# A change to a kernel

A Trainium2 kernel in raw Bass. Each change is traced through the code before it is run; then its result is given, and at the end why.

## The inputs

From the reference program:

~~~python
kernel_name = 'mk_cond_seq_d4_seqx_r8_1734e7'
~~~

The reference program's inputs, by name, type and shape:

~~~text
x: float32 [64, 32, 256]
itok_B_17_1546: int32 [64]
itok_B_1_2: int32 [64]
_lenS: int32 [64]
L0_cond_Wq: float32 [256, 256]
L0_cond_Wk: float32 [256, 256]
L0_cond_Wv: float32 [256, 256]
L0_cond_Wp: float32 [256, 256]
L0_cond_bp: float32 [256]
L0_cond_cW1: float32 [256, 1024]
L0_cond_cb1: float32 [1024]
L0_cond_cW2: float32 [1024, 256]
L0_cond_cb2: float32 [256]
L0_cond_mW1: float32 [512, 1024]
L0_cond_mb1: float32 [1024]
L0_cond_mW2: float32 [1024, 256]
L0_cond_mb2: float32 [256]
L1_cond_W_down: float32 [3, 256, 128]
L1_cond_b_down: float32 [3, 128]
L1_cond_W_up: float32 [3, 128, 256]
L1_cond_b_up: float32 [3, 256]
L1_cond_gamma: float32 [3, 256]
L1_cond_beta: float32 [3, 256]
L2_cond_W_down: float32 [3, 256, 128]
L2_cond_b_down: float32 [3, 128]
L2_cond_W_up: float32 [3, 128, 256]
L2_cond_b_up: float32 [3, 256]
L2_cond_ln_w: float32 [3, 256]
L2_cond_ln_b: float32 [3, 256]
L3_cond_W_down: float32 [3, 256, 128]
L3_cond_b_down: float32 [3, 128]
L3_cond_W_up: float32 [3, 128, 256]
L3_cond_b_up: float32 [3, 256]
L3_cond_ln_w: float32 [3, 256]
L3_cond_ln_b: float32 [3, 256]
~~~

## The kernel

This version passes the check below. Parts that the changes do not touch are left out, as marked.

~~~python
from contextlib import ExitStack
import concourse.bass as bass
from concourse import mybir
F32 = mybir.dt.float32
F32R = mybir.dt.float32r
I32 = mybir.dt.int32
ALU = mybir.AluOpType
ACT = mybir.ActivationFunctionType
AX = mybir.AxisListType
P = 128
B, T, V = 64, 32, 256
H = 4 * V
KD = 128
ROLES, LAYERS = 3, 3
VB = V // P
HB = H // P
Q = P // T
GT = 4
GR = GT * P
GB = GT * Q
NG = B // GB
# ... lines 22 to 26 left out
MIXED = (4, 5)
# ... lines 28 to 31 left out
SLOTS = 4
# ... lines 33 to 40 left out
EARLY = 3
AW = 2 * V + 1
def build(nc, x, codes, roles, Wq, Wk, Wv, Wp, bp, cW1, cb1, cW2, cb2, mW1, mb1, mW2, mb2, adapters, out):
    x_rows = x.rearrange("b t v -> (b t) v")
    out_rows = out.rearrange("b t v -> (b t) v")
    with ExitStack() as ctx:
        def sb(name, shape, dt=F32, scope=ctx):
            return scope.enter_context(nc.sbuf_tensor(name, shape, dt))
        def sem(name):
            return ctx.enter_context(nc.semaphore(name))
        bank = [ctx.enter_context(nc.psum_tensor(f"bank{i}", [P, GR], F32)) for i in range(8)]
        ident = sb("ident", [P, P])
# ... lines 53 to 111 left out
        class Slot:
            def __init__(self, n):
# ... lines 114 to 121 left out
                self.w_in = [sem(f"adapter_w_in{n}_{k}") for k in range(2)]
                self.rows_in = sem(f"adapter_rows_in{n}")
# ... lines 124 to 128 left out
                self.stored = sem(f"stored{n}")
# ... lines 130 to 143 left out
        class Last:
            def __init__(self, n, sum_bank, turn_bank):
# ... lines 146 to 167 left out
                self.stored = sem(f"last_stored{n}")
        last = [Last(n, bank[n], bank[(4, 6)[n]]) for n in range(len(LAST))]
        first_y = [bank[0], bank[1]]
# ... lines 171 to 212 left out
        x_in = [sem(f"x_in{g}") for g in range(NG)]
        first_rows_in = [sem(f"first_rows_in{t}") for t in range(GT)]
        half_turned = sem("half_turned")
        half_xT_ready = sem("half_xT_ready")
        half_y_done = sem("half_y_done")
# ... lines 218 to 231 left out
        at_hi_ready = sem("at_hi_ready")
# ... lines 233 to 236 left out
        h_lo_ready = sem("h_lo_ready")
        h_used = sem("h_used")
        cms_copied = sem("cms_copied")
        cms_hi_ready = sem("cms_hi_ready")
        cms_lo_ready = sem("cms_lo_ready")
# ... lines 242 to 249 stand in the diff
        def mm3(pe, o, w_hi_ap, w_lo_ap, r_hi_ap, r_lo_ap, first, last):
            pe.matmul(o, w_hi_ap, r_hi_ap, start=first, stop=False)
            pe.matmul(o, w_lo_ap, r_hi_ap, start=False, stop=False)
            return pe.matmul(o, w_hi_ap, r_lo_ap, start=False, stop=last)
        def linked(engine, counter, base):
# ... lines 255 to 260 left out
        def quarter(q):
            return slice(q * T, (q + 1) * T)
# ... lines 263 to 267 left out
        for n in range(HB - 2):
            core += [("D", n), ("H", n + 2)]
        core += [("D", HB - 2), ("Ha", HB), ("D", HB - 1), ("C", 0), ("Ha", HB + 1), ("Hb", HB), ("Hb", HB + 1)]
        for n in range(HB, 2 * HB - 2):
            core += [("D", n), ("H", n + 2)]
        core += [("D", 2 * HB - 2), ("D", 2 * HB - 1), ("F", 0)]
        ATTENTION = {0: {("H", 10): ("X", 2), ("H", 11): ("Y", 2), ("H", 13): ("S", 2), ("H", 14): ("P", 2),
                         ("H", 15): ("Z", 2)},
                     1: {("H", 2): ("A", 2), ("H", 3): ("B", 2), ("H", 4): ("X", 3), ("H", 5): ("Y", 3),
                         ("H", 6): ("S", 3), ("H", 7): ("P", 3), ("H", 11): ("Z", 3), ("H", 14): ("A", 3),
                         ("H", 15): ("B", 3)}}
        CHUNK_AT = {("H", n): n + 2 for n in range(2, 8)}
        SPOT = {step: n for n, step in enumerate(
            [("H", n) for n in range(2, HB)] + [("Ha", HB + 1)] + [("H", n) for n in range(HB + 2, 2 * HB)] +
            [("D", 2 * HB - 2)])}
        HALF = {step: n for n, step in enumerate(
            [("D", n) for n in range(1, HB - 1)] + [("Hb", HB + 1)] + [("D", n) for n in range(HB + 1, 2 * HB - 2)])}
        def turns(wave, spot):
            return [(w, spot - i) for i, w in enumerate(WAVES.get(wave, ()))]
        def ups(wave, spot):
            return [(w, at // 4) for w, at in turns(wave, spot) if at % 4 == 1 and 0 <= at // 4 < LAYERS]
        def downs(wave, spot):
            return [(w, at // 4) for w, at in turns(wave, spot) if at % 4 == 0 and 0 <= at // 4 < LAYERS]
        def norms(wave, spot):
            return [(w, at // 4) for w, at in turns(wave, spot) if at % 4 == 2 and 0 <= at // 4 < LAYERS]
        def starts(wave, spot):
# ... lines 294 to 303 stand in the diff
                for kind, w, layer in ([("U", *u) for u in ups(wave, spot)] + [("D", *d) for d in downs(wave, spot)] +
# ... lines 305 to 314 stand in the diff
        def slot_of(w):
            return slots[w % SLOTS]
        def w_loads(w, layer):
            return sum(1 for v in range(w % SLOTS, w + 1, SLOTS) if v not in MIXED for n in range(LAYERS)
                       if item(v, n) % 2 == item(w, layer) % 2 and (v < w or n <= layer))
        def row_loads(w, layer):
            return sum((WIN if v in MIXED else 1) * (2 if n == 0 else 1) for v in range(w % SLOTS, w + 1, SLOTS)
                       for n in range(LAYERS) if v < w or n <= layer)
        def batch_w(w, layer, q):
            return slot_of(w).w[:, q, :] if q < 2 else mixed_w[MIXED.index(w)][:, q - 2, :]
        def window_w(w, layer):
            return slot_of(w).w[:, item(w, layer) % 2, :]
        def w_is_in(engine, w, layer):
            if w in MIXED:
                engine.wait_ge(mixed_in[MIXED.index(w)], 16 * WIN * (layer + 1))
            else:
                engine.wait_ge(slot_of(w).w_in[item(w, layer) % 2], 16 * w_loads(w, layer))
        def x1_needed(w):
            return PRIMED + VB * next(n + 1 for n, (first, rows) in enumerate(GROUPS) if (w + 1) * P <= first + rows)
        def result_banks(g, n):
            first = 4 if GROUPS[g][0] >= AHEAD * GR and n < HB else 2
            return bank[first:first + VB]
        def columns(w):
            return slice(w * P, (w + 1) * P)
        def role_col(w):
            return w if w < MIXED[0] else w - len(MIXED) + MIXED_BATCHES
        def store_batches(engine, of_last, quarters):
            tail, n = last[of_last], ROLE_COLS + WIN * of_last
            places = [engine.value_load(role_table[0:1, n + q:n + q + 1], min_val=0, max_val=B - 1) for q in quarters]
            def go():
                engine.wait_ge(tail.x_ready, LAYERS + 1)
                for q, place in zip(quarters, places):
                    engine.dma_start(out[bass.ds(place, 1), :, :].rearrange("b t v -> (b t) v"), tail.x[quarter(q), :])\
                        .then_inc(tail.stored, 16)
# ... lines 349 to 351 left out
        def _(sp):
# ... lines 353 to 356 left out
                sp.dma_start(bias_rows[at:at + n, :], b.rearrange("(j p) -> j p", p=P)).then_inc(bias_in, 16)
            n = 0
            for w, k in ((cW1, 1), (cW2, 4), (mW1, 1), (mW2, 4)):
                rows = w.rearrange("(c k p) m -> c p k m", k=k, p=P)
                for c in range(rows.shape[0]):
# ... lines 362 to 367 stand in the diff
                    sp.dma_start(stage[:, n % STAGES, :].rearrange("p (k m) -> p k m", k=k), rows[c])\
                        .then_inc(stage_in[n % STAGES], 16)
                    n += 1
            assert n == NCHUNK
            for layer, (wd, bd, wu, bu, gamma, beta) in enumerate(adapters):
# ... lines 373 to 418 left out
            def window_weights(w, layer):
                slot, k = slot_of(w), item(w, layer)
                if layer == 0:
                    roles_of[w] = ([role(MIXED[0] + WIN * MIXED.index(w) + q) for q in range(WIN)] if w in MIXED
                                   else [role(role_col(w))])
                if w in MIXED:
                    if layer == 0:
                        sp.wait_ge(at_done, VB * NG)
                        sp.wait_ge(slot.x_ready, k)
                    else:
                        sp.wait_ge(filled[6], use["U", w, layer - 1] + 1)
                    for q in range(WIN):
                        load_w(batch_w(w, layer, q), roles_of[w][q], layer, mixed_in[MIXED.index(w)])
                else:
                    if k >= 2:
                        sp.wait_ge(slot.x_ready, k if w - SLOTS in MIXED and layer == 0 else k - 1)
                    load_w(slot.w[:, k % 2, :], roles_of[w][0], layer, slot.w_in[k % 2])
            def window_rows(w, layer):
                slot, k = slot_of(w), item(w, layer)
                if k >= 1:
                    sp.wait_ge(slot.x_ready, k)
                flat = slot.rows[:, :, :].rearrange("p n v -> p (n v)")
                if w in MIXED:
# ... lines 442 to 449 left out
            def last_weights():
                sp.wait_ge(h_used, PRIMED + 2 * HB * (NM - 1) + HB)
# ... lines 452 to 474 left out
            for tail in last:
                sp.wait_ge(tail.stored, 16 * WIN)
        @block.gpsimd
        def _(pool):
# ... lines 479 to 484 left out
            pool.memset(ident[:, :], 0.0).then_inc(consts_zero, 1)
# ... lines 486 to 499 left out
            def gather(g):
                for t in range(GT):
                    pool.indirect_dma_start(out=attention(g).xr[:, t, :], out_offset=None, in_=x_rows,
                                            in_offset=bass.IndirectOffsetOnAxis(ap=row_idx[:, g * GT + t:g * GT + t + 1],
                                                                                axis=0))\
                        .then_inc(x_in[g] if g else first_rows_in[t], 16)
            def store(x_tile, w, counter):
                pool.indirect_dma_start(out=out_rows, out_offset=bass.IndirectOffsetOnAxis(ap=row_idx[:, w:w + 1], axis=0),
                                        in_=x_tile[:, :], in_offset=None,
                                        bounds_check=B * T - 1, oob_is_err=False).then_inc(counter, 16)
# ... lines 510 to 512 left out
            pool.tensor_tensor(brow[:, 0, :], brow[:, 0, :], brow[:, 1, :], ALU.add).then_inc(brow_summed, 1)
# ... lines 514 to 516 left out
            def before(wave, spot):
                for w, layer in norms(wave, spot):
                    if layer == LAYERS - 1:
                        pool.wait_ge(slot_of(w).x_ready, item(w, layer) + 1)
                        store(slot_of(w).x, w, slot_of(w).stored)
            def after(wave, spot):
                for w, layer in ups(wave, spot):
                    slot, k = slot_of(w), item(w, layer)
                    pool.wait_ge(slot.var_ready, k + 1)
                    pool.tensor_tensor(slot.rstd[:, :], slot.moments[:, 1:2], minus_half[:, :], ALU.pow)\
                        .then_inc(slot.rstd_ready, 1)
# ... lines 528 to 540 left out
            for n, slot in enumerate(slots):
                pool.wait_ge(slot.stored, 16 * len(range(n, LAST[0], SLOTS)))
        @block.scalar
        def _(act):
# ... lines 545 to 547 left out
            def turned_weights(n):
                act.wait_ge(wT_turned, n + 1)
                act.activation(wT[:, n, :, :], two(bank[n][:, :]), ACT.Copy).then_inc(wT_copied, 1)
            def folded_weights(n):
                act.wait_ge(folded, n + 1)
                act.activation(fold[:, n, :, :], two(bank[3 - n][:, :]), ACT.Copy).then_inc(fold_ready, 1)
            def chunks(first, last_chunk):
                for c in range(first, last_chunk):
                    act.wait_ge(stage_in[c % STAGES], 16 * (c // STAGES + 1))
                    act.activation(high(slice(c * CHUNK, (c + 1) * CHUNK)), stage[:, c % STAGES, :], ACT.Copy)\
                        .then_inc(chunk_hi, 1)
            def first_half(stage_name, n):
                a, half_rows = attention(0), slice(n * GR // 2, (n + 1) * GR // 2)
                if stage_name == "X":
                    act.wait_ge(half_turned, n + 1)
                    act.activation(xT[:, :, half_rows], two(a.banks[n][:, :]), ACT.Copy).then_inc(half_xT_ready, 1)
                if stage_name == "Y":
                    act.wait_ge(half_y_done, n + 1)
                    act.activation(a.yz[:, :, half_rows], two(first_y[n][:, :]), ACT.Copy).then_inc(half_y_ready, 1)
            def attention_part(stage_name, g):
                a = attention(g)
                if stage_name == "X":
                    act.wait_ge(xT_turned, g)
                    for vb in range(VB):
                        act.activation(xT[:, vb, bass.ts(g, GR)], a.banks[vb][:, :], ACT.Copy).then_inc(xT_ready, 1)
                if stage_name == "Y":
                    act.wait_ge(y_done, g)
                    for vb in range(VB):
                        act.activation(a.yz[:, vb, :], a.banks[vb][:, :], ACT.Copy).then_inc(y_ready, 1)
                if stage_name == "S":
                    act.wait_ge(shifted_ready, g + 1)
                    act.activation(a.expd[:, :, :], a.shifted[:, :, :], ACT.Exp, scale=float(V) ** -0.5)\
                        .then_inc(exp_ready, 1)
                if stage_name == "Z":
                    act.wait_ge(z_done, g + 1)
                    for vb in range(VB):
                        act.activation(a.yz[:, vb, :], a.banks[vb][:, :], ACT.Copy).then_inc(z_ready, 1)
                if stage_name == "B":
                    for vb in range(VB):
                        act.wait_ge(at_done, VB * g + vb + 1)
                        act.activation(at_hi[:, g % 2, vb, :], a.banks[vb][:, :], ACT.Identity,
                                       bias=bias[:, BP + vb:BP + vb + 1]).then_inc(at_hi_ready, 1)
            def part(step, n, g):
                rows = slice(0, GROUPS[g][1])
                if step in ("H", "Hb"):
                    b = (CB1 if n < HB else MB1) + n % HB
                    act.wait_ge(hidden_done, 2 * HB * g + n + 1)
                    act.wait_ge(h_lo_ready, PRIMED + 2 * HB * g + max(n - 1, 0))
                    act.activation(h_full[:, n % 2, rows], bank[n % 2][:, rows], ACT.Gelu, bias=bias[:, b:b + 1])\
                        .then_inc(gelu_done, 1)
                    act.wait_ge(gelu_done, PRIMED + 2 * HB * g + n + 1)
                    act.wait_ge(h_used, PRIMED + 2 * HB * g + max(n - 1, 0))
                    act.activation(h_hi[:, n % 2, rows], h_full[:, n % 2, rows], ACT.Copy).then_inc(h_hi_ready, 1)
                if step == "C":
                    for vb in range(VB):
                        act.wait_ge(cms_copied, VB * g + vb + 1)
                        act.activation(cms_hi[:, vb, rows], cms[:, vb, rows], ACT.Copy).then_inc(cms_hi_ready, 1)
            def after(wave, spot):
                for w, layer in downs(wave, spot):
                    b = bank_of("D", w)
                    act.wait_ge(filled[b], use["D", w, layer] + 1)
# ... lines 609 to 615 stand in the diff
                    if n >= 2:
                        act.wait_ge(filled[6], use["U", *items[n - 2][1:]] + 1)
                    act.activation(window_h[:, n % 2, :], bank[b][:, 0:P], ACT.Gelu,
                                   bias=window_w(w, layer)[:, 2 * V:AW]).then_inc(emptied[b], 1)
# ... lines 620 to 626 stand in the diff
                        for q in range(WIN):
                            ins = act.activation(window_h[:, n % 2, quarter(q)], bank[b][:, quarter(q)], ACT.Gelu,
                                                 bias=batch_w(w, layer, q)[:, 2 * V:AW])
                        ins.then_inc(emptied[b], 1)
                for w, layer in turned(wave, spot):
                    n = order["T", w, layer]
                    act.wait_ge(filled[7], use["T", w, layer] + 1)
                    if n >= 2:
                        read_by = next(t[1:] for t, m in order.items() if t[0] == "T" and m == n - 2)
                        act.wait_ge(filled[bank_of("D", read_by[0])], use["D", *read_by] + 1)
                    act.activation(window_xT[:, n % 2, :, :], two(bank[7][:, 0:V]), ACT.Copy).then_inc(emptied[7], 1)
# ... lines 638 to 648 left out
            chunks(0, 1)
            folded_weights(1)
            act.wait_ge(bias_turned, 1)
            act.activation(bias[:, :], bank[3][:, 0:22], ACT.Copy).then_inc(bias_ready, 1)
            first_half("X", 0)
# ... lines 654 to 663 stand in the diff
            attention_part("S", 1)
            attention_part("B", 0)
            attention_part("Z", 1)
            for g in range(NM):
                for step in core:
                    part(*step, g)
                    if g == 0 and step == ("H", 1):
                        attention_part("B", 1)
# ... lines 672 to 675 left out
                    if g == 0 and step in CHUNK_AT:
                        chunks(CHUNK_AT[step], CHUNK_AT[step] + 1)
                    if g == 0 and step == ("H", 6):
                        act.wait_ge(acol_turned, 1)
                        act.activation(acol[:, :], bank[6][:, 0:21], ACT.Copy).then_inc(acol_ready, 1)
                    if step in ATTENTION.get(g, {}):
                        attention_part(*ATTENTION[g][step])
# ... lines 683 to 692 left out
        def _(dve):
# ... lines 694 to 709 left out
            link(dve.tensor_tensor(role_t, roles_i[:, :], neg, ALU.add))
# ... lines 711 to 715 left out
            dve.tensor_reduce(counts[:, :], same[:, :, :], AX.X, ALU.add)
# ... lines 717 to 723 left out
            link(dve.tensor_reduce(sums[:, :], parts[:, :, :], AX.X, ALU.add))
            dve.tensor_tensor(own_left, left_upto, left_before, ALU.subtract)
            link(dve.tensor_scalar(pure, all_before, nth, left_upto, ALU.add, ALU.subtract))
            dve.tensor_tensor(is_left, nth, own_left, ALU.is_lt)
            link(dve.tensor_scalar(place, pure, float(MIXED_AT), left_all, ALU.is_ge, ALU.mult))
            link(dve.tensor_tensor(pure, pure, place, ALU.add))
            link(dve.tensor_scalar(place, left_before, nth, float(MIXED_AT), ALU.add, ALU.add))
            link(dve.tensor_tensor(place, place, pure, ALU.subtract))
            link(dve.scalar_tensor_tensor(place, place, is_left, pure, ALU.mult, ALU.add))
# ... lines 733 to 739 left out
            dve.tensor_scalar(row_idx[:, :], bank[7][:, 0:NW], float(T), row_in_batch[:, :],
                              ALU.mult, ALU.add).then_inc(rows_known, 1)
            def sorted_roles():
                dve.wait_ge(sorted_ready, 1)
                dve.tensor_copy(role_table[:, :], bank[6][0:1, B:B + ROLE_COLS + LAST_BATCHES]).then_inc(roles_known, 1)
            def sorted_tables():
                dve.wait_ge(bias_ready, 1)
                for vb in range(VB):
                    ins = dve.tensor_scalar(cms_bias[:, vb, :], bank[6][:, 0:B], feature_id[:, vb:vb + 1],
                                            bias[:, CB2 + vb:CB2 + vb + 1], ALU.is_equal, ALU.add)
                ins.then_inc(tables_ready, 1)
            def down_biases():
# ... lines 752 to 754 left out
                dve.tensor_tensor(dbias[:, ROLES:ROLES * LAYERS], acol[:, ROLES:ROLES * LAYERS],
                                  bank[7][:, 0:ROLES * (LAYERS - 1)], ALU.subtract).then_inc(down_bias_ready, 1)
            def chunks(first, last_chunk):
                for c in range(first, last_chunk):
                    cols = slice(c * CHUNK, (c + 1) * CHUNK)
                    dve.wait_ge(chunk_hi, c + 1)
                    dve.tensor_tensor(low(cols), stage[:, c % STAGES, :], high(cols).bitcast(F32),
                                      ALU.subtract).then_inc(chunk_lo, 1)
            def attention_part(stage_name, g):
                a = attention(g)
                if stage_name == "S":
                    link = linked(dve, softmax_step, SOFTMAX_STEPS * g)
                    dve.wait_ge(scores_done, g + 1)
                    scores = a.banks[0][:, 0:GT * T].rearrange("p (i t) -> p i t", t=T)
                    link(dve.tensor_reduce(a.row_max[:, :], scores, AX.X, ALU.max))
                    dve.tensor_tensor(a.shifted[:, :, :], scores, a.row_max[:, :].unsqueeze(2).to_broadcast([P, GT, T]),
                                      ALU.subtract).then_inc(shifted_ready, 1)
                if stage_name == "P":
                    link = linked(dve, softmax_step, SOFTMAX_STEPS * g + 1)
                    dve.wait_ge(exp_ready, g + 1)
                    link(dve.tensor_reduce(a.row_sum[:, 0, :], a.expd[:, :, :], AX.X, ALU.add))
                    link(dve.reciprocal(a.row_sum[:, 1, :], a.row_sum[:, 0, :]))
                    link(dve.tensor_tensor(a.expd[:, :, :], a.expd[:, :, :],
                                           a.row_sum[:, 1, :].unsqueeze(2).to_broadcast([P, GT, T]), ALU.mult))
                    dve.wait_ge(pd_clear, 2)
                    for q in range(Q):
# ... lines 781 to 788 stand in the diff
            def part(step, n, g):
                first, size = GROUPS[g]
                rows, cols, batches = slice(0, size), slice(first, first + size), slice(first // T, (first + size) // T)
                if step in ("H", "Hb"):
                    dve.wait_ge(h_hi_ready, 2 * HB * g + n + 1)
                    dve.tensor_tensor(h_lo[:, n % 2, rows], h_full[:, n % 2, rows], h_hi[:, n % 2, rows].bitcast(F32),
                                      ALU.subtract).then_inc(h_lo_ready, 1)
                if step == "C":
                    if g == 0:
                        dve.wait_ge(chunk_lo, NCHUNK)
                    dve.wait_ge(h_used, PRIMED + 2 * HB * g + HB)
                    for vb in range(VB):
                        dve.tensor_tensor(
                            cms[:, vb, rows].rearrange("p (b t) -> p b t", t=T),
                            result_banks(g, 0)[vb][:, rows].rearrange("p (b t) -> p b t", t=T),
                            cms_bias[:, vb, batches].unsqueeze(2).to_broadcast([P, size // T, T]), ALU.add)\
                            .then_inc(cms_copied, 1)
# ... lines 806 to 809 left out
                if step == "H" and n - HB - 2 in range(VB):
                    vb = n - HB - 2
                    dve.tensor_tensor(xT[:, vb, cols], xT[:, vb, cols], cms[:, vb, rows], ALU.add).then_inc(base_ready, 1)
                if step == "F":
                    dve.wait_ge(h_used, PRIMED + 2 * HB * (g + 1))
                    dve.wait_ge(base_ready, VB * (g + 1))
                    for vb in range(VB):
                        dve.scalar_tensor_tensor(cms[:, vb, rows], result_banks(g, HB)[vb][:, rows], bias[:, MB2 + vb:MB2 + vb + 1],
                                                 xT[:, vb, cols], ALU.add, ALU.add).then_inc(mod_summed, 1)
                if step == "E":
                    for vb in range(VB):
                        dve.wait_ge(mod_summed, VB * g + vb + 1)
                        dve.tensor_scalar(xT[:, vb, cols], cms[:, vb, rows], 0.0, 1.0, ALU.max, ALU.min)\
                            .then_inc(x1_ready, 1)
            def before(wave, spot):
                for w, layer in norms(wave, spot):
                    slot, k = slot_of(w), item(w, layer)
                    dve.wait_ge(slot.rstd_ready, k + 1)
# ... lines 828 to 840 stand in the diff
                    if layer == 0:
                        dve.wait_ge(emptied[bank_of("S", w)], use["S", w, 0] + 1)
                    else:
                        dve.wait_ge(slot.x_ready, k)
                    dve.tensor_tensor(slot.y[:, :], bank[6][:, 0:V], slot.x[:, :], ALU.add).then_inc(emptied[6], 1)
            def after(wave, spot):
                for w, layer in ups(wave, spot):
                    slot, k = slot_of(w), item(w, layer)
                    dve.wait_ge(emptied[6], use["U", w, layer] + 1)
                    dve.bn_stats(slot.stats[:, 0:6], slot.y[:, :]).then_inc(slot.stats_step, 1)
                    dve.wait_ge(slot.stats_step, k + 1)
                    dve.bn_aggr(slot.moments[:, :], slot.stats[:, :]).then_inc(slot.var_ready, 1)
                    dve.wait_ge(slot.var_ready, k + 1)
# ... lines 854 to 859 stand in the diff
                    dve.memset(tile.stats[:, 8:9], V * EPS).then_inc(eps_ready, 1)
            def last_sum(tail):
                dve.wait_ge(tail.loaded, 16 * 3)
                dve.wait_ge(tail.turned, 1)
                dve.tensor_tensor(tail.x[:, :], tail.sum_bank[:, 0:V], tail.up_bias[:, :], ALU.add).then_inc(tail.x_ready, 1)
# ... lines 865 to 870 left out
                dve.wait_ge(tail.var_ready, layer + 1)
                dve.scalar_tensor_tensor(tail.y[:, :], tail.sum_bank[:, 0:V], tail.moments[:, 0:1],
                                         tail.rows[:, layer, 0, :], ALU.subtract, ALU.mult).then_inc(tail.centred, 1)
            def last_norm(tail, layer):
                dve.wait_ge(tail.centred, layer + 1)
                dve.wait_ge(tail.rstd_ready, layer + 1)
# ... lines 877 to 886 stand in the diff
            attention_part("S", 1)
            attention_part("P", 1)
            attention_part("B", 0)
            for g in range(NM):
                for step in core:
# ... lines 892 to 896 left out
                    if g == 0 and step == ("H", 1):
                        attention_part("B", 1)
                    if step in SPOT:
                        after(g, SPOT[step])
                    if g == 0 and step in CHUNK_AT:
                        chunks(CHUNK_AT[step], CHUNK_AT[step] + 1)
                    if g == 0 and step == ("H", 7):
                        down_biases()
                    if g == 0 and step == ("H", HB + 2):
# ... lines 906 to 909 left out
                    if g == NM - 1 and step == ("H", HB + 2):
                        dve.wait_ge(h_used, PRIMED + 2 * HB * g + HB)
                        eps_sets(last)
                    if g == 1 and step == ("H", 0):
                        dve.wait_ge(eps_ready, 2 * SLOTS)
                    if step in ATTENTION.get(g, {}):
                        attention_part(*ATTENTION[g][step])
            dve.wait_ge(eps_ready, 2 * (SLOTS + len(last)))
# ... lines 918 to 929 left out
        def _(pe):
            pe.sem_inc(h_used, PRIMED)
            def turn_weights(n):
                pe.wait_ge(raw_in[n], 16)
                for eb in range(VB):
                    for db in range(VB):
                        ins = pe.transpose(bank[n][:, eb * V + db * P:eb * V + (db + 1) * P],
                                           raw[:, n, db, eb * P:(eb + 1) * P], ident[:, :])
                ins.then_inc(wT_turned, 1)
            def fold_weights(n, lhs, rhs):
                for db in range(VB):
                    for eb in range(VB):
                        ins = pe.matmul(bank[3 - n][:, db * V:(db + 1) * V], lhs[:, eb, db * P:(db + 1) * P],
# ... lines 943 to 948 stand in the diff
            for q in range(Q):
                ins = pe.matmul(bank[7][quarter(q), 0:NW], own_id[0:B, quarter(q)], onehot[:, q:B:Q],
                                start=True, stop=True)
            ins.then_inc(rows_turned, 1)
            pe.wait_ge(code_ready, 1)
            pe.matmul(bank[6][:, 0:B], code_rep[:, :], onehot[:, :], start=True, stop=True)
            ends = MIXED_AT + MIXED_BATCHES
            for at, cols in ((0, slice(0, MIXED_AT, WIN)), (MIXED[0], slice(MIXED_AT, ends)),
                             (MIXED[0] + MIXED_BATCHES, slice(ends, B, WIN))):
                n = len(range(B)[cols])
                pe.matmul(bank[6][0:1, B + at:B + at + n], rk[:, 1, B:B + 1], onehot[:, cols], start=True, stop=True)
            pe.matmul(bank[6][0:1, B + ROLE_COLS:B + ROLE_COLS + LAST_BATCHES], own_id[0:B, 0:1], onehot[:, B - LAST_BATCHES:B],
# ... lines 961 to 963 left out
            def first_half(stage_name, n):
                a, half_rows = attention(0), slice(n * GR // 2, (n + 1) * GR // 2)
                if stage_name == "X":
                    for i in range(n * GT // 2, (n + 1) * GT // 2):
                        pe.wait_ge(first_rows_in[i], 16)
                        for vb in range(VB):
                            at = vb * GR // 2 + i % (GT // 2) * P
                            ins = pe.transpose(a.banks[n][:, at:at + P], a.xr[:, i, vb * P:(vb + 1) * P],
                                               ident[:, :])
                    ins.then_inc(half_turned, 1)
                if stage_name == "Y":
# ... lines 975 to 979 left out
                    ins.then_inc(half_y_done, 1)
            def attention_part(stage_name, g):
                a, first = attention(g), g * GR
                if stage_name == "X":
                    pe.wait_ge(x_in[g], 16 * GT)
                    if g == 1:
                        pe.wait_ge(tables_ready, 1)
                    if g > 1:
                        pe.wait_ge(at_hi_ready, VB * (1 if g == 2 else 3))
                        pe.wait_ge(at_lo_ready, VB * (1 if g == 2 else 3))
                    for vb in range(VB):
                        for i in range(GT):
                            ins = pe.transpose(a.banks[vb][:, i * P:(i + 1) * P], a.xr[:, i, vb * P:(vb + 1) * P],
                                               ident[:, :])
# ... lines 994 to 1001 left out
                if stage_name == "S":
# ... lines 1003 to 1006 left out
                    for i in range(GT):
                        for k in range(VB):
                            for q in range(Q):
                                at = i * P + q * T
                                ins = pe.matmul(a.banks[0][quarter(q), i * T:(i + 1) * T], a.yz[:, k, at:at + T],
                                                xT[:, k, bass.ds(first + at, T)], start=(k == 0), stop=(k == VB - 1))
                    ins.then_inc(scores_done, 1)
                if stage_name == "Z":
                    pe.wait_ge(pd_ready, g + 1)
                    for vb in range(VB):
                        for i in range(GT):
# ... lines 1018 to 1027 left out
            def down_biases():
                pe.wait_ge(acol_ready, 1)
                for layer in range(1, LAYERS):
                    for r in range(ROLES):
                        at = ROLES * (layer - 1) + r
                        for k in range(VB):
                            c = 9 + VB * at + k
                            ins = pe.matmul(bank[7][:, at:at + 1], prep_w[:, at, k * KD:(k + 1) * KD],
                                            acol[:, c:c + 1], start=(k == 0), stop=(k == VB - 1))
                ins.then_inc(down_bias_done, 1)
            def part(step, n, g):
                first, size = GROUPS[g]
                rows, own, ring = slice(0, size), slice(first % GR, first % GR + size), first // GR % 2
                if step in ("H", "Ha", "Hb"):
                    w, j = (CW1, n) if n < HB else (MW1, n - HB)
                    k_all = VB if n < HB else 2 * VB
                    ks = range(VB) if step == "Ha" else range(VB, 2 * VB) if step == "Hb" else range(k_all)
                    if step != "Hb":
                        pe.wait_ge(gelu_done, PRIMED + 2 * HB * g + max(n - 1, 0))
                    if n == 0:
                        pe.wait_ge(at_hi_ready, VB * (first // GR + 1))
                        pe.wait_ge(at_lo_ready, VB * (first // GR + 1))
                    if g == 0 and n in (0, HB):
                        pe.wait_ge(chunk_lo, 2 if n == 0 else 8)
                    o = bank[n % 2][:, rows]
                    if n == HB and step == "Hb":
# ... lines 1054 to 1071 left out
                if step == "D":
                    w, j = (CW2, n) if n < HB else (MW2, n - HB)
                    pe.wait_ge(h_hi_ready, 2 * HB * g + n + 1)
                    results = result_banks(g, n)
                    if n in (0, HB):
                        if result_banks(g, 0)[0] is result_banks(g, HB)[0]:
                            if n == HB:
                                pe.wait_ge(cms_copied, VB * (g + 1))
                            elif g > 0:
# ... lines 1081 to 1089 stand in the diff
                        cols = slice(w + j * V + ob * P, w + j * V + (ob + 1) * P)
                        pe.matmul(results[ob][:, rows], high(cols), h_hi[:, n % 2, rows], start=(j == 0), stop=False)
                        pe.matmul(results[ob][:, rows], low(cols), h_hi[:, n % 2, rows], start=False, stop=False)
                    pe.wait_ge(h_lo_ready, PRIMED + 2 * HB * g + n + 1)
                    for ob in range(VB):
                        cols = slice(w + j * V + ob * P, w + j * V + (ob + 1) * P)
                        ins = pe.matmul(results[ob][:, rows], high(cols), h_lo[:, n % 2, rows], start=False,
                                        stop=(j == HB - 1))
# ... lines 1098 to 1105 stand in the diff
                        for q in range(WIN):
                            ins = pe.matmul(bank[6][quarter(q), 0:V], window_h[:, n % 2, quarter(q)],
                                            batch_w(w, layer, q)[:, V:2 * V], start=True, stop=True)
                    else:
                        ins = pe.matmul(bank[6][:, 0:V], window_h[:, n % 2, :], window_w(w, layer)[:, V:2 * V],
                                        start=True, stop=True)
                    ins.then_inc(filled[6], 1)
                for w, layer in downs(wave, spot):
                    b = bank_of("D", w)
# ... lines 1115 to 1117 left out
                    else:
                        pe.wait_ge(emptied[7], use["T", w, layer] + 1)
                    if use["D", w, layer]:
                        pe.wait_ge(emptied[b], use["D", w, layer])
                    for vb in range(VB):
                        rows = (xT[:, vb, columns(w)] if layer == 0
                                else window_xT[:, order["T", w, layer] % 2, vb, :])
                        down = slice(vb * KD, (vb + 1) * KD)
                        if w in MIXED:
                            for q in range(WIN):
                                ins = pe.matmul(bank[b][quarter(q), 0:KD], rows[:, quarter(q)], batch_w(w, layer, q)[:, down],
                                                start=(vb == 0), stop=(vb == VB - 1))
                        else:
                            ins = pe.matmul(bank[b][:, 0:P], window_w(w, layer)[:, down], rows,
                                            start=(vb == 0), stop=(vb == VB - 1))
                    ins.then_inc(filled[b], 1)
# ... lines 1134 to 1144 stand in the diff
                        ins = pe.transpose(bank[b][:, vb * P:(vb + 1) * P], xT[:, vb, columns(w)], ident[:, :])
                    ins.then_inc(filled[b], 1)
                for w, layer in turned(wave, spot):
                    slot, k = slot_of(w), item(w, layer - 1)
                    pe.wait_ge(slot.x_ready, k + 1)
                    if use["T", w, layer]:
                        pe.wait_ge(emptied[7], use["T", w, layer])
                    for vb in range(VB):
                        ins = pe.transpose(bank[7][:, vb * P:(vb + 1) * P], slot.x[:, vb * P:(vb + 1) * P], ident[:, :])
                    ins.then_inc(filled[7], 1)
            def last_first_sum(n):
                tail, w = last[n], LAST[n]
                for vb in range(VB):
                    ins = pe.transpose(tail.sum_bank[:, vb * P:(vb + 1) * P], xT[:, vb, columns(w)], ident[:, :])
                ins.then_inc(tail.turned, 1)
            def last_turn(n, layer):
# ... lines 1161 to 1163 left out
                for vb in range(VB):
                    ins = pe.transpose(tail.turn_bank[:, vb * P:(vb + 1) * P], tail.x[:, vb * P:(vb + 1) * P], ident[:, :])
                ins.then_inc(tail.turned, 1)
            def last_residual(n, layer):
                tail = last[n]
                pe.wait_ge(tail.x_ready, layer + 1)
                pe.matmul(tail.sum_bank[:, 0:V], ident[:, :], tail.x[:, :], start=True, stop=False)
# ... lines 1171 to 1186 left out
            fold_weights(1, wT[:, 2], raw[:, 3])
            pe.wait_ge(bias_in, 16 * 5)
            pe.wait_ge(fold_ready, 1)
            pe.transpose(bank[3][:, 0:22], bias_rows[:, :], ident[0:22, 0:22]).then_inc(bias_turned, 1)
            first_half("X", 0)
# ... lines 1192 to 1199 stand in the diff
            pe.wait_ge(fold_ready, 2)
            attention_part("A", 0)
            attention_part("Z", 1)
            for g in range(NM):
                for step in core:
                    part(*step, g)
                    if g == 0 and step == ("H", 1):
                        attention_part("A", 1)
# ... lines 1208 to 1211 left out
                    if g == 0 and step == ("H", 6):
                        pe.wait_ge(at_hi_ready, VB * AHEAD)
                        pe.wait_ge(at_lo_ready, VB * AHEAD)
                        pe.wait_ge(adapter_in, 16 * ADAPTER_DMAS)
                        pe.transpose(bank[6][:, 0:21], acol_rows[:, :], ident[0:21, 0:21]).then_inc(acol_turned, 1)
                    if g == 0 and step == ("H", 7):
                        down_biases()
                    if step in ATTENTION.get(g, {}):
                        attention_part(*ATTENTION[g][step])
            pe.wait_ge(x1_ready, PRIMED + VB * NM)
            pe.wait_ge(gelu_done, PRIMED + 2 * HB * NM)
            pe.wait_ge(cms_copied, VB * NM)
            pe.wait_ge(emptied[6], used[6])
# ... lines 1225 to 1246 left out
def kernel(**inputs):
# ... lines 1248 to 1253 left out
    def declare(name):
        a = _np.ascontiguousarray(inputs[name])
        arrays[f"in_{name}"] = a
        return nc.dram_tensor(f"in_{name}", a.shape, _mybir.dt.from_np(a.dtype), kind="ExternalInput").ap()
    args = [declare(n) for n in _INS]
    adapters = [[declare(n) for n in names] for names in _INS_ADAPTERS]
    out = nc.dram_tensor("out_0", (64, 32, 256), _mybir.dt.float32, kind="ExternalOutput").ap()
# ... lines 1261 to 1263 left out
~~~

## The check

Each version is built for the chip and then run in the instruction-level simulator with its race detector on. The run must end, and the outputs must be finite and agree with the reference within bounds. A version can fail by a data race, a semaphore race, a deadlock, NaN or inf, wrong values, a read of memory that it has not written, or a refusal by the build. The simulator fills memory that was never written with NaN and refuses most reads of bytes that still belong to an earlier tile. The race detector takes semaphore waits and drains, with what follows from them, as order. Queue order serves between TensorE's matmuls and transposes, except in the row-tile case below; on another engine it does not order a compute instruction's write after an earlier compute instruction's read, whatever the distance. It also counts as data races, when nothing orders them, two engines on one PSUM bank and 32-partition quadrant, reads included; two matmuls from different row tiles of one tiling mode into one bank and quadrant; and two Pool instructions in which different Q7 cores both read or both write the same 16 partitions, the cores being counted from each operand's start partition. A wait on an engine's compute instruction covers its earlier compute instructions. Most reads of SBUF or PSUM bytes last written under another tensor's name are refused, padding included.

## Change 1, to the kernel above

~~~diff
--- before.py
+++ after.py
@@ -242,8 +242,8 @@
         base_ready = sem("base_ready")
         mod_summed = sem("mod_summed")
         x1_ready = sem("x1_ready")
-        filled = {b: sem(f"filled{b}") for b in (6, 7)}
-        emptied = {b: sem(f"emptied{b}") for b in (6, 7)}
+        filled = {b: sem(f"filled{b}") for b in (2, 3, 5, 6, 7)}
+        emptied = {b: sem(f"emptied{b}") for b in (2, 3, 5, 6, 7)}
         mixed_in = [sem(f"mixed_in{w}") for w in MIXED]
         stage_in = [sem(f"stage_in{s}") for s in range(STAGES)]
         block = ctx.enter_context(nc.Block())
@@ -294,10 +294,15 @@
             return [w for w, at in turns(wave, spot) if at == 0]
         def turned(wave, spot):
             return [(w, at // 4 + 1) for w, at in turns(wave, spot) if at % 4 == 3 and 1 <= at // 4 + 1 < LAYERS]
-        def bank_of(kind, w):
-            return {"U": 6, "T": 7, "S": 6, "D": 7, "M": 7}[kind]
+        def bank_of(kind, w, layer=0):
+            if kind == "S" and w >= SLOTS:
+                return 2
+            if kind == "M":
+                return 3 if w % SLOTS + 4 * layer < HB - 2 else 5
+            return {"U": 6, "T": 7, "S": 6, "D": 7}[kind]
         use, order = {}, {}
         used = {b: 0 for b in filled}
+        used_after = {}
         kinds = {k: 0 for k in "UDMST"}
         for wave in WAVES:
             for spot in range(SPOTS):
@@ -305,10 +310,11 @@
                                        [("M", *d) for d in downs(wave, spot) if d[0] in MIXED] +
                                        [("S", w, 0) for w in starts(wave, spot)] +
                                        [("T", *t) for t in turned(wave, spot)]):
-                    use[kind, w, layer] = used[bank_of(kind, w)]
+                    use[kind, w, layer] = used[bank_of(kind, w, layer)]
                     order[kind, w, layer] = kinds[kind]
-                    used[bank_of(kind, w)] += 1
+                    used[bank_of(kind, w, layer)] += 1
                     kinds[kind] += 1
+            used_after[wave] = dict(used)
         items = sorted((n, w, layer) for (kind, w, layer), n in order.items() if kind == "D")
         def item(w, layer):
             return LAYERS * (w // SLOTS) + layer
@@ -362,6 +368,7 @@
                     if n == EARLY:
                         for t in range(GT):
                             sp.wait_ge(first_rows_in[t], 16)
+                    if n == EARLY + 1:
                         sp.wait_ge(x_in[1], 16 * GT)
                     if n >= STAGES:
                         sp.wait_ge(chunk_lo, n - STAGES + 1)
@@ -609,7 +616,7 @@
                     if w in MIXED:
                         if order["M", w, layer]:
                             read_by = next(m[1:] for m, n in order.items() if m[0] == "M" and n == order["M", w, layer] - 1)
-                            act.wait_ge(filled[b], use["M", *read_by] + 1)
+                            act.wait_ge(filled[bank_of("M", *read_by)], use["M", *read_by] + 1)
                         act.activation(hidden_rows[:, :], bank[b][:, 0:KD], ACT.Copy).then_inc(emptied[b], 1)
                         continue
                     n = order["D", w, layer]
@@ -620,7 +627,7 @@
             def half(wave, spot):
                 for w, layer in downs(wave, spot):
                     if w in MIXED:
-                        b, n = bank_of("M", w), order["D", w, layer]
+                        b, n = bank_of("M", w, layer), order["D", w, layer]
                         act.wait_ge(filled[b], use["M", w, layer] + 1)
                         if n >= 2:
                             act.wait_ge(filled[6], use["U", *items[n - 2][1:]] + 1)
@@ -654,10 +661,10 @@
             first_half("X", 1)
             chunks(1, 2)
             first_half("Y", 0)
+            chunks(2, 3)
             first_half("Y", 1)
-            chunks(2, 3)
+            attention_part("X", 1)
             attention_part("S", 0)
-            attention_part("X", 1)
             chunks(3, 4)
             attention_part("Y", 1)
             attention_part("Z", 0)
@@ -781,8 +788,8 @@
                         ins = dve.transpose(a.pd[quarter(q), :, quarter(q)], a.expd[quarter(q), :, :])
                     ins.then_inc(pd_ready, 1)
                 if stage_name == "B":
-                    dve.wait_ge(at_hi_ready, VB * (g + 1))
-                    for vb in range(VB):
+                    for vb in range(VB):
+                        dve.wait_ge(at_hi_ready, VB * g + vb + 1)
                         dve.scalar_tensor_tensor(at_lo[:, g % 2, vb, :], a.banks[vb][:, :], bias[:, BP + vb:BP + vb + 1],
                                                  at_hi[:, g % 2, vb, :].bitcast(F32), ALU.add, ALU.subtract)\
                             .then_inc(at_lo_ready, 1)
@@ -828,13 +835,6 @@
                     dve.wait_ge(slot.centred, k + 1)
                     dve.scalar_tensor_tensor(slot.x[:, :], slot.y[:, :], slot.rstd[:, :], slot.rows[:, 1, :],
                                              ALU.mult, ALU.add).then_inc(slot.x_ready, 1)
-                for w in starts(wave, spot - 1):
-                    slot, b = slot_of(w), bank_of("S", w)
-                    dve.wait_ge(slot.rows_in, 16 * row_loads(w, 0))
-                    dve.wait_ge(filled[b], use["S", w, 0] + 1)
-                    if w >= SLOTS:
-                        dve.wait_ge(slot.stored, 16 * (w // SLOTS))
-                    dve.tensor_tensor(slot.x[:, :], bank[b][:, 0:V], slot.up_bias[:, :], ALU.add).then_inc(emptied[b], 1)
                 for w, layer in ups(wave, spot):
                     slot, k = slot_of(w), item(w, layer)
                     dve.wait_ge(filled[6], use["U", w, layer] + 1)
@@ -854,6 +854,13 @@
                     dve.wait_ge(slot.rows_in, 16 * row_loads(w, layer))
                     dve.scalar_tensor_tensor(slot.y[:, :], slot.y[:, :], slot.moments[:, 0:1], slot.rows[:, 0, :],
                                              ALU.subtract, ALU.mult).then_inc(slot.centred, 1)
+                for w in starts(wave, spot):
+                    slot, b = slot_of(w), bank_of("S", w)
+                    dve.wait_ge(slot.rows_in, 16 * row_loads(w, 0))
+                    dve.wait_ge(filled[b], use["S", w, 0] + 1)
+                    if w >= SLOTS:
+                        dve.wait_ge(slot.stored, 16 * (w // SLOTS))
+                    dve.tensor_tensor(slot.x[:, :], bank[b][:, 0:V], slot.up_bias[:, :], ALU.add).then_inc(emptied[b], 1)
             def eps_sets(tiles):
                 for tile in tiles:
                     dve.memset(tile.stats[:, 6:8], 0.0).then_inc(eps_ready, 1)
@@ -877,10 +884,9 @@
                 dve.scalar_tensor_tensor(tail.x[:, :], tail.y[:, :], tail.rstd[:, :], tail.rows[:, layer, 1, :],
                                          ALU.mult, ALU.add).then_inc(tail.x_ready, 1)
             sorted_roles()
-            dve.wait_ge(first_rows_in[GT - 2], 16)
-            chunks(0, 2)
             sorted_tables()
-            chunks(2, 3)
+            dve.wait_ge(half_y_done, 1)
+            chunks(0, 3)
             attention_part("S", 0)
             attention_part("P", 0)
             chunks(3, 4)
@@ -943,6 +949,8 @@
                                         rhs[:, eb, :], start=(eb == 0), stop=(eb == VB - 1))
                 ins.then_inc(folded, 1)
             pe.wait_ge(ident_ready, 1)
+            for _ in range(15):
+                pe.matmul(bank[5][:, 0:P], ident[:, :], ident[:, :], start=True, stop=True)
             for n in range(3):
                 turn_weights(n)
             pe.wait_ge(onehot_ready, 1)
@@ -1081,9 +1089,14 @@
                                 pe.wait_ge(mod_summed, VB * g)
                         elif n == HB:
                             pe.wait_ge(mod_summed, VB * g)
+                            for b in (2, 3):
+                                if used_after[g][b]:
+                                    pe.wait_ge(emptied[b], used_after[g][b])
                         else:
                             pe.wait_ge(at_lo_ready, VB * NG)
                             pe.wait_ge(cms_copied, VB * g)
+                            if used_after[g - 1][5]:
+                                pe.wait_ge(emptied[5], used_after[g - 1][5])
                     if g == 0 and n in (0, HB):
                         pe.wait_ge(chunk_lo, 4 if n == 0 else NCHUNK)
                     for ob in range(VB):
@@ -1098,8 +1111,11 @@
                     ins.then_inc(h_used, 1)
             def after(wave, spot):
                 for w, layer in ups(wave, spot):
-                    n, b = order["U", w, layer], bank_of("D", w)
-                    pe.wait_ge(emptied[b], use["M" if w in MIXED else "D", w, layer] + 1)
+                    n = order["U", w, layer]
+                    if w in MIXED:
+                        pe.wait_ge(emptied[bank_of("M", w, layer)], use["M", w, layer] + 1)
+                    else:
+                        pe.wait_ge(emptied[bank_of("D", w)], use["D", w, layer] + 1)
                     if use["U", w, layer]:
                         pe.wait_ge(emptied[6], use["U", w, layer])
                     if w in MIXED:
@@ -1134,11 +1150,19 @@
             def half(wave, spot):
                 for w, layer in downs(wave, spot):
                     if w in MIXED:
-                        b = bank_of("M", w)
-                        pe.wait_ge(emptied[b], use["M", w, layer])
+                        b = bank_of("M", w, layer)
+                        if b == 3:
+                            pe.wait_ge(mod_summed, VB * wave)
+                        else:
+                            pe.wait_ge(cms_copied, VB * (wave + 1))
+                        pe.wait_ge(emptied[bank_of("D", w)], use["D", w, layer] + 1)
+                        if use["M", w, layer]:
+                            pe.wait_ge(emptied[b], use["M", w, layer])
                         pe.transpose(bank[b][:, 0:P], hidden_rows[:, :], ident[:, :]).then_inc(filled[b], 1)
                 for w in starts(wave, spot):
                     b = bank_of("S", w)
+                    if b == 2:
+                        pe.wait_ge(mod_summed, VB * wave)
                     if use["S", w, 0]:
                         pe.wait_ge(emptied[b], use["S", w, 0])
                     for vb in range(VB):
@@ -1192,8 +1216,8 @@
             first_half("X", 1)
             first_half("Y", 0)
             first_half("Y", 1)
+            attention_part("X", 1)
             attention_part("S", 0)
-            attention_part("X", 1)
             attention_part("Y", 1)
             attention_part("Z", 0)
             attention_part("S", 1)
~~~

### Trace

1. Hunks in order.
 - `filled`/`emptied` gain banks 2, 3, 5 (six semaphores).
 - `bank_of` sends S of w >= SLOTS to bank 2 and M to bank 3 or 5; `used_after` is recorded per wave.
 - SP moves the `x_in[1]` wait from chunk EARLY=3 to chunk 4.
 - ACT takes `bank_of("M", *read_by)` and a layered M bank; `chunks(2, 3)` and `X` of group 1 move earlier.
 - DVE "B" waits per vb.
 - DVE S moves from `before(spot+1)` to the end of `after(spot)`.
 - The DVE start order changes, gated by `half_y_done`.
 - PE gains 15 matmuls into bank 5.
 - PE "D" gains waits on banks 2, 3, 5; U, M and S get new waits.
 - PE runs `X` of group 1 before `S` of group 0.

2. Startup: can it deadlock? DVE runs `sorted_tables` (`bias_ready`), then `half_y_done >= 1`, then chunks 0 to 2 on `chunk_hi`. ACT order is chunk 0, fold, bias, X0, X1, chunk 1, Y0, chunk 2, Y1. PE's halves X0, X1, Y0 are answered by ACT's halves, and no printed line in them waits on `chunk_lo`. ACT's chunk copies wait on `stage_in` only. SP's chunk 3 needs `first_rows_in`, and chunk 4 needs `x_in[1]`, filled by Pool's gather. None of these edges runs back to DVE's chunks, so there is no cycle.

3. Does the dropped `first_rows_in[GT - 2]` wait on DVE protect anything? `half_y_done` 1 comes from a PE instruction issued after X0 and X1, which wait on all four `first_rows_in`. The new wait is the stronger one.

4. `X` of group 1 ahead of `S` of group 0. PE and ACT make the same swap. PE waits `x_in[1]` and `tables_ready`; the latter is a late DVE instruction, so it also covers DVE's earlier reads of banks 6 and 7. ACT's X(1) waits `xT_turned >= 1` and writes xT columns 512 to 1023, disjoint from group 0. ACT's S(0) waits `shifted_ready`, from DVE after chunk 2, whose ACT half is already issued. The definition of `attention(g).banks` is left out; the `tables_ready` wait and the later bank 6 transpose, which waits on `at_hi_ready` for AHEAD groups, fit banks holding 6, apart from `first_y` in banks 0 and 1. No conflict shows.

5. The 15 matmuls: `ident` is complete at `ident_ready`. Operands are F32, the output is 128 columns of one bank, and each is `start=True`. Nothing reads the result. Later PE writes to bank 5 follow in the queue, and the Trainium skill's TensorE page states that MATMULs start and complete in program order. They are full-array, so no row-tile conflict.

6. "B" per vb: ACT increments `at_hi_ready` in order, each after reading `a.banks[vb]`. DVE at vb=0 waits VB*g+1, so ACT is done with that bank and is at most on the other one. Overwriting `at_lo[g % 2]` stays behind `at_done` through ACT, and that PE instruction follows all of group g-2's readers. Closed.

7. Which spots use which bank? SPOT gives H2..H7 = 0..5, HALF gives D1..D6 = 0..5, Hb9 = 6, D9..D13 = 7..11. WAVES is left out; slots and `turns` fit four windows a wave, with window w at spot w%4. Then S falls at spots 0..3. M of windows 4 and 5 falls at 0, 4, 8 and 1, 5, 9. The test `w % SLOTS + 4 * layer < 6` gives bank 3 for 0, 1, 4, 5 and bank 5 for 8, 9.

8. Are banks 2 and 3 free then? For windows 4 and up the wave's first half must accumulate in banks 4 and 5, as `result_banks` gives from AHEAD*GR. PE waits `mod_summed, VB * wave`: in wave 2 that is 4, both F reads of wave 1. So DVE has left banks 2 and 3. The last use is D6, before D8. D8 waits `emptied[2]` and `emptied[3]` at `used_after[g]`; those spots precede D8, so the totals are reachable. Is the total ever out of reach, a use in the second half? S at 3 at most, M on bank 3 at 5 at most: no.

9. Bank 5: M at D10 and D11 waits `cms_copied, VB * (wave + 1)` = 6 in wave 2, set in step C, before Ha9. The next wave's D0 waits `emptied[5]` at `used_after[g - 1][5]` = 2. That covers ACT's Gelu read. The key g-1 is at least 1, and wave 1 holds windows under the same reading.

10. Does M still follow the write of `hidden_rows`? The old wait on bank 7 implied it. Now `emptied[bank_of("D", w)], use["D", w, layer] + 1` says it directly. ACT's rewrite of `hidden_rows` waits on the previous M through its own bank's `filled`. U for a mixed window waits the M bank's `emptied`, so `window_h` is written. Bank 7's counts now hold D and T only, and ACT raises them in that order: `after`, then `half`.

11. The S move: does DVE block on something that needs DVE later? In wave 2 at H2, DVE has written h_lo 2, then waits `filled[2]` from PE's half(0) at D1. D1 needs h_hi and h_lo 1; the preceding M needs ACT's copy and `mod_summed` 4, all earlier. ACT's Gelu 3 needs h_lo of 0 and 1 only. In wave 1, H3: DVE's S at spot 1 waits PE's D2, then B of group 2 runs; PE's X of group 3 at H4 needs that B and comes after D2. Also in wave 1, spot 3 at H5: D4 follows PE's Y(3), which needs ACT's X(3) only. No cycle.

12. Order of `emptied[6]`: U in `before(spot)`, S (w < 4) in `after(spot)`, next U in `before(spot+1)`; this matches the U, M, S, T numbering. `rows_in`, `filled`, `stored` waits travelled with the block. Window 7's `stored` needs Pool's store from wave 1 spot 13, already behind. SP's load sequence is left out; rows for layer 0 wait only on the previous window's `x_ready`.

13. Semaphore ownership: `emptied[2]` is raised by DVE alone, 3 and 5 by ACT alone, `filled` by PE. Six more names against the 256 on the core, of which some are reserved; the total cannot be formed.

14. Weighing: the riskiest new access is PE's write into banks 2, 3 and 5 between accumulation groups; `mod_summed`, `cms_copied` and the `emptied` waits before D8 and D0 close both sides. What remains open is WAVES, the attention banks and SP's load order. The forecast is a pass.

Verdict before the run: it passes the check (chance of passing: 85 in 100).

### Result

The version passed the check. It also gave the right result on a Trainium2 chip.

## Why change 1 passed

A near version failed with a semaphore race:

~~~text
SemaphoreRace: DVE (I-2522) waits for semaphore $200 x_in1 >= 32, which can be met by Pool (I-1344) (incremented it to 16), Pool (I-1347) (incremented it to 32) and also by Pool (I-1350) (incremented it to 48), Pool (I-1353) (incremented it to 64): on hardware the wait may pass after either.
~~~

From that version to this one:

~~~diff
--- before.py
+++ after.py
@@ -886,5 +886,5 @@
             sorted_roles()
             sorted_tables()
-            dve.wait_ge(x_in[1], 16 * 2)
+            dve.wait_ge(half_y_done, 1)
             chunks(0, 3)
             attention_part("S", 0)
~~~

The easiest place to break is DVE's wait ahead of `chunks(0, 3)`: `dve.wait_ge(half_y_done, 1)`. A wait is sound only if one fixed set of increments can meet it. PE alone raises `half_y_done`, once at the end of each `first_half("Y", n)`, so 1 means the first call. The Trainium skill's TensorE page says MATMULs start and complete in program order, so the second call cannot meet the wait first.

The near version waited `x_in[1], 16 * 2`. For group 1, `gather` issues GT = 4 indirect DMAs, each adding 16 to the same `x_in[1]`, for a total of 64. The message says 32 can be reached by Pool I-1344 and I-1347, or also by I-1350 and I-1353. The skill's DMA page agrees: DMAs in flight that share a semaphore can fill each other's count, so a partial total names no transfer. The printed `x_in[1]` waits on SP and PE ask for the whole `16 * GT`.

In the printed lines, the chunks' own data is guarded by `chunk_hi` in both versions. The near wait therefore looks like a matter of timing; whether passing it early would harm a chip was not run.

The trace in hindsight. The forecast was right. Steps 2 and 3 come nearest: step 3 places the first `half_y_done` after X0 and X1 in the PE queue, but no step asks which increments can meet that wait, the point on which the near version failed. A clause in step 6 does not hold up. Steps 4, 7, 8, 9 and 11 rested on left-out definitions (attention banks, WAVES, AHEAD, GROUPS). Step 6's "follows all of group g-2's readers" is very likely false for group 3: in trip 1 PE issues `A` of group 3 after H14 and before H15, and H15, by `k_all` and the `Ha` split, still reads the attention slot of group 1 (its operand lines are left out). The overwrite is safe for another reason: ACT reaches `B` only after its `hidden_done` wait for H15, and DVE's `B` waits on ACT's. The pass settles, for the checker, the doubts left open over WAVES, the attention banks and SP's load order.

To carry over. When a start-up wait is moved to another semaphore, list every increment of it and ask whether the count can be met in only one way: a partial count over several DMAs in flight together on one semaphore cannot, while a count over matmuls of one PE queue can.
